# AdaLN block: tanh recurrence, second norm and gated recurrent feed-forward

A Trainium2 kernel in Tile, and a series of changes to it. Each change is traced through the code, then its result is given.

The kernel cuts each of the eight sequences into `J = 16` chunks of `L = 64` steps and advances all 128 chunks together, keeping normalised inputs in `T` and hidden states in `H`. A warm-up over the last 56 steps estimates each chunk's end state in `E`; a second sweep starts from these states, and `compare` sets a flag that makes a `tc.If` block redo everything chunk by chunk when the ends differ by more than `TOL`. TensorE runs matmuls and transposes into eight PSUM banks (tags `mm` 3, `rec` 2, `gate` 3), ScalarE the activations and most evacuations, VectorE the norms, and GpSimd the `pow` and some adds. `Behind` carries 32 items, four groups of eight batches, through projection, second norm, gates and output, while the generators `gate_tables` and `weights` prepare tables and transposed weights between steps. Tile derives the semaphores from the order in which the code accesses the tiles, and gives pool slots at first write.

## The reference

~~~python
import numpy as np
import jax
import jax.numpy as jnp
def _softmax(x, axis=-1):
    return jax.nn.softmax(x, axis=axis)
def _gelu(x):
    return jax.nn.gelu(x, approximate=True)
def _silu(x):
    return jax.nn.silu(x)
def _sigmoid(x):
    return jax.nn.sigmoid(x)
def _layernorm(x, axis=-1, eps=1e-05):
    m = jnp.mean(x, axis=axis, keepdims=True)
    v = jnp.var(x, axis=axis, keepdims=True)
    return (x - m) / jnp.sqrt(v + eps)
def _scatter_add(tgt, idx, src, axis=0):
    return tgt.at[idx].add(src)
def _segment_sum(src, seg, n):
    return jax.ops.segment_sum(src, seg, n)
kernel_name = 'mk_adaln_d1_jaxref_r4_bd4b18'
def setup_inputs(seed: int=0):
    np.random.seed(seed)
    _w = jnp.asarray
    def _L0_attn_setup():
        import jax, jax.numpy as jnp
        import numpy as np
        LN_EPS = 1e-05
        key = jax.random.key(seed)
        ks = jax.random.split(key, 4)
        B_, S, D = (32, 256, 256)
        return {'x': jax.random.normal(ks[0], (B_, S, D), dtype=jnp.float32), 'A': jax.random.normal(ks[1], (D, D), dtype=jnp.float32) * 0.01, 'B': jax.random.normal(ks[2], (D, D), dtype=jnp.float32) * 0.01, 'C': jax.random.normal(ks[3], (D, D), dtype=jnp.float32) * 0.01, 'gamma': jnp.ones((D,), dtype=jnp.float32), 'beta': jnp.zeros((D,), dtype=jnp.float32)}
    _L0_attn_in = _L0_attn_setup()
    def _L0_ffn_setup():
        import jax, jax.numpy as jnp
        import numpy as np
        from jax import lax
        T, B, I, M, O = (64, 64, 256, 256, 256)
        def _xavier(key, shape):
            fan_out, fan_in = shape
            limit = float(np.sqrt(6.0 / (fan_in + fan_out)))
            return jax.random.uniform(key, shape, jnp.float32, -limit, limit)
        key = jax.random.key(seed)
        ks = jax.random.split(key, 9)
        x = jax.random.normal(ks[0], (T, B, I), jnp.float32)
        return {'x': x, 'wf': _xavier(ks[1], (M, I)), 'uf': _xavier(ks[2], (M, M)), 'bf': jnp.zeros((M,), jnp.float32), 'wi': _xavier(ks[3], (M, I)), 'ui': _xavier(ks[4], (M, M)), 'bi': jnp.zeros((M,), jnp.float32), 'wc': _xavier(ks[5], (M, I)), 'uc': _xavier(ks[6], (M, M)), 'bc': jnp.zeros((M,), jnp.float32), 'wo': _xavier(ks[7], (O, I)), 'uo': _xavier(ks[8], (O, M)), 'bo': jnp.zeros((O,), jnp.float32), 'in_c': jnp.zeros((M,), jnp.float32)}
    _L0_ffn_in = _L0_ffn_setup()
    _L0_c = _w((lambda *s: np.random.randn(*s).astype(np.float32) * 0.05)(8, 256))
    _L0_wmod = _w((lambda *s: np.random.randn(*s).astype(np.float32) * 0.05)(256, 6 * 256) * 256 ** (-0.5))
    _d = {'L0_attn_x': _L0_attn_in['x'], 'L0_attn_A': _L0_attn_in['A'], 'L0_attn_B': _L0_attn_in['B'], 'L0_attn_C': _L0_attn_in['C'], 'L0_attn_gamma': _L0_attn_in['gamma'], 'L0_attn_beta': _L0_attn_in['beta'], 'L0_ffn_wf': _L0_ffn_in['wf'], 'L0_ffn_uf': _L0_ffn_in['uf'], 'L0_ffn_bf': _L0_ffn_in['bf'], 'L0_ffn_wi': _L0_ffn_in['wi'], 'L0_ffn_ui': _L0_ffn_in['ui'], 'L0_ffn_bi': _L0_ffn_in['bi'], 'L0_ffn_wc': _L0_ffn_in['wc'], 'L0_ffn_uc': _L0_ffn_in['uc'], 'L0_ffn_bc': _L0_ffn_in['bc'], 'L0_ffn_wo': _L0_ffn_in['wo'], 'L0_ffn_uo': _L0_ffn_in['uo'], 'L0_ffn_bo': _L0_ffn_in['bo'], 'L0_ffn_in_c': _L0_ffn_in['in_c'], 'L0_c': _L0_c, 'L0_wmod': _L0_wmod}
    _x0 = _d['L0_attn_x']
    _d['L0_attn_x'] = jax.random.normal(jax.random.fold_in(jax.random.key(seed), 1), (8, 1024, 256), dtype=_x0.dtype)
    del _x0
    return _d
def reference(L0_attn_x, L0_attn_A, L0_attn_B, L0_attn_C, L0_attn_gamma, L0_attn_beta, L0_ffn_wf, L0_ffn_uf, L0_ffn_bf, L0_ffn_wi, L0_ffn_ui, L0_ffn_bi, L0_ffn_wc, L0_ffn_uc, L0_ffn_bc, L0_ffn_wo, L0_ffn_uo, L0_ffn_bo, L0_ffn_in_c, L0_c, L0_wmod):
    def _L0_attn_ref(x, A, B, C, gamma, beta):
        import jax, jax.numpy as jnp
        import numpy as np
        LN_EPS = 1e-05
        batch, seq_len, d = x.shape
        xb = jnp.einsum('bsd,ed->sbe', x, B)
        def step(h, xb_t):
            h = jnp.tanh(h @ A.T + xb_t)
            y = h @ C.T
            return (h, y)
        h0 = jnp.zeros((batch, d), dtype=x.dtype)
        _, ys = jax.lax.scan(step, h0, xb)
        out = jnp.transpose(ys, (1, 0, 2)) + x
        mu = jnp.mean(out, axis=-1, keepdims=True)
        var = jnp.mean(jnp.square(out - mu), axis=-1, keepdims=True)
        return (out - mu) * jax.lax.rsqrt(var + LN_EPS) * gamma + beta
    def _L0_ffn_ref(x, wf, uf, bf, wi, ui, bi, wc, uc, bc, wo, uo, bo, in_c):
        import jax, jax.numpy as jnp
        import numpy as np
        from jax import lax
        T, B, I, M, O = (64, 64, 256, 256, 256)
        def _xavier(key, shape):
            fan_out, fan_in = shape
            limit = float(np.sqrt(6.0 / (fan_in + fan_out)))
            return jax.random.uniform(key, shape, jnp.float32, -limit, limit)
        batch = x.shape[1]
        c0 = jnp.broadcast_to(in_c, (batch, in_c.shape[0]))
        def step(c, xt):
            ft = jax.nn.sigmoid(xt @ wf.T + c @ uf.T + bf)
            it = jax.nn.sigmoid(xt @ wi.T + c @ ui.T + bi)
            gt = jnp.tanh(xt @ wc.T + c @ uc.T + bc)
            c = ft * c + it * gt
            return (c, None)
        c_final, _ = lax.scan(step, c0, x)
        h = jnp.tanh(jnp.einsum('tbi,oi->tbo', x, wo) + c_final @ uo.T + bo)
        return h
    x = L0_attn_x
    mod = (_silu(L0_c) @ L0_wmod).reshape(L0_c.shape[0], 6, 1, -1)
    sa, ca, ga, sb, cb, gb = (mod[:, 0], mod[:, 1], mod[:, 2], mod[:, 3], mod[:, 4], mod[:, 5])
    ga = (2 * (ga >= 0) - 1) * jnp.maximum(jnp.abs(ga), 0.25)
    gb = (2 * (gb >= 0) - 1) * jnp.maximum(jnp.abs(gb), 0.25)
    h = _layernorm(x, axis=-1) * (1 + ca) + sa
    x = x + ga * _L0_attn_ref(h, L0_attn_A, L0_attn_B, L0_attn_C, L0_attn_gamma, L0_attn_beta)
    h = _layernorm(x, axis=-1) * (1 + cb) + sb
    x = x + gb * _L0_ffn_ref(h, L0_ffn_wf, L0_ffn_uf, L0_ffn_bf, L0_ffn_wi, L0_ffn_ui, L0_ffn_bi, L0_ffn_wc, L0_ffn_uc, L0_ffn_bc, L0_ffn_wo, L0_ffn_uo, L0_ffn_bo, L0_ffn_in_c)
    return x
_drawn_inputs = setup_inputs
def setup_inputs(seed=0):
    import zlib
    import numpy as np
    out = dict(_drawn_inputs(seed))
    spreads = {'L0_attn_gamma': (1.0, 0.2),
     'L0_attn_beta': (0.0, 0.36),
     'L0_ffn_bf': (0.0, 0.8),
     'L0_ffn_bi': (0.0, 0.8),
     'L0_ffn_bc': (0.0, 0.657),
     'L0_ffn_bo': (0.0, 0.489),
     'L0_ffn_in_c': (0.0, 0.8)}
    factors = {'L0_attn_A': 8.0,
     'L0_attn_B': 8.0,
     'L0_attn_C': 8.0,
     'L0_ffn_wf': 2.867,
     'L0_ffn_uf': 5.144,
     'L0_ffn_ui': 4.082}
    for name, (base, spread) in spreads.items():
        noise = np.random.default_rng([zlib.crc32(name.encode()), seed]).standard_normal(out[name].shape)
        drawn = base * np.exp(spread * noise) if base else spread * noise
        out[name] = jnp.asarray(drawn.astype(out[name].dtype))
    for name, factor in factors.items():
        out[name] = (out[name] * factor).astype(out[name].dtype)
    return out
~~~

## The kernel

This version passes the check below.

~~~python
from collections import deque
from contextlib import ExitStack
import concourse.bass as bass
import concourse.tile as tile
from concourse import mybir
from concourse.masks import make_identity
from concourse._compat import with_exitstack
F32 = mybir.dt.float32
I32 = mybir.dt.int32
AF = mybir.ActivationFunctionType
ALU = mybir.AluOpType
AX = mybir.AxisListType
PSUM = bass.MemoryType.PSUM
DRAM = bass.MemoryType.DRAM
P = 128
NB = 8
S = 1024
D = 256
KC = D // P
J = 16
L = S // J
WARM = 56
UNIT = 8
GROUP = 16
NGROUP = L // GROUP
TOL = 2.0 ** -20
EPS = 1e-5
FLOOR = 0.25
@with_exitstack
def adaln_kernel(
    ctx: ExitStack,
    tc: tile.TileContext,
    x: bass.AP,
    A: bass.AP,
    B: bass.AP,
    C: bass.AP,
    gamma: bass.AP,
    beta: bass.AP,
    wf: bass.AP,
    uf: bass.AP,
    bf: bass.AP,
    wi: bass.AP,
    ui: bass.AP,
    bi: bass.AP,
    wc: bass.AP,
    uc: bass.AP,
    bc: bass.AP,
    wo: bass.AP,
    uo: bass.AP,
    bo: bass.AP,
    in_c: bass.AP,
    c: bass.AP,
    wmod: bass.AP,
    out: bass.AP,
):
    nc = tc.nc
    ctx.enter_context(tc.manual_schedule())
    const = ctx.enter_context(tc.tile_pool(name="const", bufs=1))
    big = ctx.enter_context(tc.tile_pool(name="big", bufs=1))
    ld = ctx.enter_context(tc.tile_pool(name="ld", bufs=6))
    late = ctx.enter_context(tc.tile_pool(name="late", bufs=1))
    gates_p = ctx.enter_context(tc.tile_pool(name="gates_p", bufs=5))
    cpool = ctx.enter_context(tc.tile_pool(name="cpool", bufs=2))
    small = ctx.enter_context(tc.tile_pool(name="small", bufs=3))
    dram = ctx.enter_context(tc.tile_pool(name="dram", bufs=1, space=DRAM))
    psum = ctx.enter_context(tc.tile_pool(name="psum", bufs=3, space=PSUM))
    def bank(shape, name, tag="mm", bufs=3):
        n = 1
        for v in shape[1:]:
            n *= v
        t = psum.tile([P, 512], F32, tag=tag, name=name, bufs=bufs)[: shape[0], :n]
        if len(shape) == 3:
            t = t.rearrange("p (a b) -> p a b", a=shape[1])
        return t
    def rec_bank(wide=False):
        return bank([P, KC, NB * J], "rec", *(("mm", 3) if wide else ("rec", 2)))
    def load_tile(name):
        return ld.tile([P, 2, D], F32, tag="ld", name=name)
    T = big.tile([P, KC, NB, L * J], F32, name="T")
    H = big.tile([P, KC, NB, L * J], F32, name="H")
    E = big.tile([P, KC, NB, J + 1], F32, name="E")
    def at_step(s):
        return slice(s * J, (s + 1) * J)
    ident = const.tile([P, P], F32, name="ident")
    make_identity(nc, ident)
    mhalf = const.tile([P, 4], F32, name="mhalf")
    nc.gpsimd.memset(mhalf, -0.5)
    ones = const.tile([P, 1], F32, name="ones")
    nc.gpsimd.memset(ones, 1.0)
    nc.gpsimd.memset(E, 0.0)
    wT = {n: const.tile([P, KC, D], F32, name=f"{n}T") for n in
          ("A", "B", "C", "wf", "uf", "wi", "ui", "wc", "uc", "wo", "uo")}
    bias = {n: const.tile([P, KC], F32, name=f"{n}_col") for n in ("bf", "bi", "bc", "in_c")}
    first = {n: const.tile([P, KC], F32, name=f"{n}_first") for n in ("bf", "bi", "bc")}
    bo_bc = const.tile([P, D], F32, name="bo_bc")
    mods = const.tile([P, 4, NB], F32, name="mods")
    gg = const.tile([P, NB, D], F32, name="gg")
    gbeta = const.tile([P, NB, D], F32, name="gbeta")
    gb = const.tile([P, NB, D], F32, name="gb")
    scT = const.tile([P, KC, NB], F32, name="scT")
    scR = const.tile([P, KC, P], F32, name="scR")
    rows = dram.tile([3, NB * D], F32, name="rows")
    h1_rows = dram.tile([NB, S, D], F32, name="h1_rows")
    def unit_rows(t, b, u):
        return t[b].rearrange("(j s) d -> s j d", j=J)[u * UNIT : (u + 1) * UNIT]
    def by_step(t):
        return t.rearrange("b (j s) d -> (b j) s d", j=J)
    def x_place(u):
        spots = {2: (0, 2), 3: (0, 3), 4: (1, 3)}
        if u in (0, 1):
            return [gates_p.tile([P, 2, D], F32, tag="gate", name=f"x{u}") for _ in range(4)]
        if u in spots:
            k, pair = spots[u]
            t = H[:, k, :, pair * 2 * P : (pair + 1) * 2 * P]
        else:
            t = {5: gg, 6: gbeta, 7: gb}[u]
        return [t[:, :4, :], t[:, 4:, :]]
    def load_mod(col, queue):
        w = load_tile(f"wm_{col}")
        queue.dma_start(w, wmod[:, col * D : (col + 1) * D].rearrange("(k p) j -> p k j", p=P))
        return w
    def load_weight(src, name, queue):
        w = load_tile(f"{name}_nat")
        queue.dma_start(w, src.rearrange("(o p) i -> p o i", p=P))
        return w
    def silu_c():
        pair = load_tile("c_sb")
        c_sb, sig = pair[:NB, 0, :], pair[:NB, 1, :]
        nc.scalar.dma_start(c_sb, c)
        return c_sb, sig
    def silu_t(c_sb, sig):
        nc.scalar.activation(sig, c_sb, AF.Sigmoid)
        nc.vector.tensor_tensor(sig, c_sb, sig, ALU.mult)
        ps = bank([P, KC, NB], "scT_ps")
        for k in range(KC):
            nc.tensor.transpose(ps[:, k, :], sig[:, k * P : (k + 1) * P], ident[:NB, :NB])
        nc.scalar.copy(scT, ps)
        nc.vector.tensor_copy(
            scR.rearrange("p k (b j) -> p k b j", b=NB),
            ps.unsqueeze(3).to_broadcast([P, KC, NB, J]),
        )
    def mod_rows(w, i):
        ps = bank([P, D], f"row_ps_{i}", "gate")
        for k in range(KC):
            nc.tensor.matmul(ps, scR[:, k, :], w[:, k, :], start=(k == 0), stop=(k == KC - 1))
        if i == 0:
            nc.scalar.copy(row_mod[:, 0, :], ps)
        else:
            nc.scalar.add(row_mod[:, 1, :], ps, 1.0)
    def mod_cols(w, i, j0):
        ps = bank([P, 2, NB], f"mod_ps_{i}", "gate")
        for o in range(KC):
            for k in range(KC):
                nc.tensor.matmul(
                    ps[:, o, :], w[:, k, o * P : (o + 1) * P], scT[:, k, :],
                    start=(k == 0), stop=(k == KC - 1),
                )
            if o == KC - 1:
                dst = mods[:, j0 + 2 * i : j0 + 2 * i + 2, :]
                if i == 0:
                    nc.scalar.copy(dst, ps)
                else:
                    nc.scalar.add(dst, ps, 1.0)
            yield 4
    def gate_rows(wa, wb, gm):
        ps = bank([NB, 2, D], "gate_ps", "gate")
        for g, w in enumerate((wa, wb)):
            for k in range(KC):
                nc.tensor.matmul(
                    ps[:, g, :], scT[:, k, :], w[:, k, :], start=(k == 0), stop=(k == KC - 1)
                )
        sgn, mag = load_tile("sgn")[:NB, :, :], load_tile("mag")[:NB, :, :]
        nc.vector.tensor_scalar(sgn, ps, 0.0, 2.0, ALU.is_ge, ALU.mult)
        nc.vector.tensor_scalar(sgn, sgn, -1.0, None, ALU.add)
        yield
        nc.vector.tensor_tensor(mag, sgn, ps, ALU.mult)
        yield
        nc.vector.scalar_tensor_tensor(mag, mag, FLOOR, sgn, ALU.max, ALU.mult)
        yield
        for i in range(2):
            nc.vector.tensor_tensor(sgn[:, i, :], mag[:, 0, :], gm[:, i, :], ALU.mult)
        for i, src in enumerate((sgn[:, 0, :], sgn[:, 1, :], mag[:, 1, :])):
            nc.sync.dma_start(rows[i].rearrange("(b d) -> b d", b=NB), src)
    def spread(i):
        dst = (gbeta, gg, gb)[i]
        nc.sync.dma_start(dst.rearrange("p b d -> p (b d)"), rows[(1, 0, 2)[i]].partition_broadcast(P))
    def transposed(name, w, tag, copy=None):
        ps = bank([P, KC, D], f"{name}_ps", tag)
        for k in range(KC):
            for o in range(KC):
                nc.tensor.transpose(
                    ps[:, k, o * P : (o + 1) * P], w[:, o, k * P : (k + 1) * P], ident
                )
            if k == KC - 1:
                (copy or nc.scalar.copy)(wT[name], ps)
            yield 2
    def whole(parts):
        for _ in parts:
            pass
    def first_bias():
        for n, w in (("bf", "uf"), ("bi", "ui"), ("bc", "uc")):
            ps = bank([P, KC], f"{n}_ps", "gate")
            for m in range(KC):
                for k in range(KC):
                    nc.tensor.matmul(
                        ps[:, m : m + 1], wT[w][:, k, m * P : (m + 1) * P],
                        bias["in_c"][:, k : k + 1], start=(k == 0), stop=(k == KC - 1),
                    )
            for m in range(KC):
                nc.scalar.activation(
                    first[n][:, m : m + 1], ps[:, m : m + 1], AF.Identity,
                    bias=bias[n][:, m : m + 1],
                )
            yield 8
    def stats(dst, src, tag):
        st = small.tile([P, 6], F32, tag=f"st{tag}", name=f"st{tag}")
        nc.vector.bn_stats(st, src)
        nc.vector.bn_aggr(dst, st)
    def rstd_of(mv, n, tag):
        v = small.tile([P, n], F32, tag=f"v{tag}", name=f"v{tag}")
        nc.vector.tensor_scalar(v, mv[:, :, 1], EPS, None, ALU.add)
        r = small.tile([P, n], F32, tag=f"r{tag}", name=f"r{tag}", bufs=6)
        nc.gpsimd.tensor_tensor(r, v, mhalf[:, :n], ALU.pow)
        return r
    class FirstNorm:
        def __init__(self, keep=False):
            self.keep, self.tiles, self.ends, self.known, self.tp = keep, [], {}, {}, {}
        def load(self, s0, t):
            n = t.shape[1]
            nc.sync.dma_start(t, by_step(x)[:, s0 : s0 + n, :])
            self.tiles += [(s0 + q, t[:, q, :]) for q in range(n)]
            if self.keep:
                self.ends[s0 + n - 1] = (s0, t)
        def load_unit(self, u):
            for i, t in enumerate(x_place(u)):
                self.load(u * UNIT + i * t.shape[1], t)
        def measure(self, i):
            if i >= len(self.tiles):
                return
            n = 2 if i < 4 else 4
            if i % n == 0:
                self.mv = small.tile([P, 4, 2], F32, tag="mv1", name="mv1")[:, :n, :]
            stats(self.mv[:, i % n, :], self.tiles[i][1], "1")
            if i % n == n - 1:
                r = rstd_of(self.mv, n, "1")
                for q in range(n):
                    self.known[i - i % n + q] = (self.mv[:, q, 0:1], r[:, q : q + 1])
        def shift(self, i):
            if i >= len(self.tiles):
                return
            row, (m, r) = self.tiles[i][1], self.known.pop(i)
            nc.vector.scalar_tensor_tensor(
                row, row, m, row_mod[:, 1, :], ALU.subtract, ALU.mult
            )
            nc.vector.scalar_tensor_tensor(row, row, r, row_mod[:, 0, :], ALU.mult, ALU.add)
            if self.tiles[i][0] in self.ends:
                s0, t = self.ends[self.tiles[i][0]]
                nc.sync.dma_start(by_step(h1_rows)[:, s0 : s0 + t.shape[1], :], t)
        def turn(self, i):
            if i >= len(self.tiles):
                return
            tp = self.tp[i] = bank([P, KC, P], "tp1", "gate")
            for k in range(KC):
                nc.tensor.transpose(
                    tp[:, k, :], self.tiles[i][1][:, k * P : (k + 1) * P], ident
                )
        def place(self, i):
            if i in self.tp:
                nc.scalar.copy(T[:, :, :, at_step(self.tiles[i][0])], split(self.tp.pop(i)))
    def seed_b(s, wide=False):
        ps = rec_bank(wide)
        for k in range(KC):
            for m in range(KC):
                nc.tensor.matmul(
                    ps[:, m, :], wT["B"][:, k, m * P : (m + 1) * P], T[:, k, :, at_step(s)],
                    start=(k == 0 and m == 0), stop=False, skip_group_check=True,
                )
        return ps
    def seed_h(s):
        ps = rec_bank()
        nc.scalar.copy(split(ps), H[:, :, :, at_step(s)])
        return ps
    def split(ps):
        return ps.rearrange("p k (b j) -> p k b j", b=NB)
    def keep_b(ps, s):
        nc.scalar.copy(H[:, :, :, at_step(s)], split(ps))
    def add_a(ps, src):
        for k in range(KC):
            for m in range(KC):
                nc.tensor.matmul(
                    ps[:, m, :], wT["A"][:, k, m * P : (m + 1) * P], src[:, k, :, :],
                    start=False, stop=(k == KC - 1), skip_group_check=True,
                )
    starts, ends = E[:, :, :, 0:J], E[:, :, :, 1 : J + 1]
    class Sweep:
        def __init__(self, keep, direct=0):
            self.keep, self.direct, self.src, self.ps = keep, direct, starts, {}
        def seed(self, s):
            if s < L and s not in self.ps:
                self.ps[s] = seed_b(s) if s < self.direct else seed_h(s)
        def step(self, s):
            ps = self.ps.pop(s)
            add_a(ps, self.src)
            self.seed(s + 1)
            if self.keep:
                dst = H[:, :, :, at_step(s)]
            elif s == L - 1:
                dst = ends
            else:
                dst = split(load_tile("h")[:, :, : NB * J])
            nc.scalar.activation(dst, split(ps), AF.Tanh)
            self.src = dst
    class Behind:
        def __init__(self):
            self.xt, self.py, self.r3, self.po, self.pre, self.o = {}, {}, {}, {}, {}, {}
            self.ct, self.ut, self.h1 = {}, {}, {}
        def at(self, i):
            g, b = divmod(i, NB)
            return g, b, slice(g * 2 * P, (g + 1) * 2 * P)
        def load(self, i, pool=None):
            g, b, _ = self.at(i)
            for name, to, src in (("xt", self.xt, x), ("h1", self.h1, h1_rows)):
                if pool is None:
                    t = to[i] = load_tile(name)
                else:
                    t = to[i] = pool.tile([P, 2, D], F32, tag="gate", name=name)
                for q in range(2):
                    nc.sync.dma_start(t[:, q, :], unit_rows(src, b, 2 * g + q))
        def add_beta(self, i):
            g, b, _ = self.at(i)
            nc.gpsimd.tensor_tensor(
                self.xt[i], self.xt[i],
                gbeta[:, b, :].unsqueeze(1).to_broadcast([P, 2, D]), ALU.add,
            )
        def project(self, i, halves=(0, 1)):
            g, b, _ = self.at(i)
            py = bank([P, len(halves), D], "py")
            self.py[i, halves] = py
            for n, q in enumerate(halves):
                cq = slice((2 * g + q) * P, (2 * g + q + 1) * P)
                for k in range(KC):
                    nc.tensor.matmul(
                        py[:, n, :], H[:, k, b, cq], wT["C"][:, k, :],
                        start=(k == 0), stop=(k == KC - 1),
                    )
        def norms(self, i, halves=(0, 1)):
            g, b, cols = self.at(i)
            py, xt, h1 = self.py.pop((i, halves)), self.xt[i], self.h1[i]
            n = len(halves)
            nc.vector.tensor_tensor(py, py, h1[:, halves[0] : halves[0] + n, :], ALU.add)
            mv = small.tile([P, 2, 2], F32, tag="mv2", name="mv2")[:, :n, :]
            for m in range(n):
                stats(mv[:, m, :], py[:, m, :], "2")
            r = rstd_of(mv, n, "2")
            for m, q in enumerate(halves):
                nc.vector.scalar_tensor_tensor(
                    T[:, q, b, cols], py[:, m, :], mv[:, m, 0:1], gg[:, b, :],
                    ALU.subtract, ALU.mult,
                )
            mv3 = small.tile([P, 2, 2], F32, tag="mv3", name="mv3")[:, :n, :]
            for m, q in enumerate(halves):
                row = xt[:, q, :] if halves == (0,) else H[:, q, b, cols]
                nc.vector.scalar_tensor_tensor(
                    row, T[:, q, b, cols], r[:, m : m + 1], xt[:, q, :], ALU.mult, ALU.add
                )
                stats(mv3[:, m, :], row, "3")
            r3 = rstd_of(mv3, n, "3")
            nmr = small.tile([P, 2], F32, tag="nmr", name="nmr", bufs=6)[:, :n]
            for m, q in enumerate(halves):
                nc.vector.tensor_scalar(
                    nmr[:, m : m + 1], mv3[:, m, 0:1], r3[:, m : m + 1], -1.0, ALU.mult, ALU.mult
                )
                self.r3[i, q] = (nmr[:, m : m + 1], r3[:, m : m + 1])
        def second_rows(self, i):
            g, b, cols = self.at(i)
            for q in range(2):
                nmr, r3 = self.r3.pop((i, q))
                nc.scalar.activation(
                    T[:, q, b, cols], H[:, q, b, cols], AF.Identity, bias=nmr, scale=r3
                )
        def second(self, i):
            g, b, cols = self.at(i)
            tp = bank([P, KC, 2 * P], "tp2")
            for q in range(2):
                for k in range(KC):
                    nc.tensor.transpose(
                        tp[:, k, q * P : (q + 1) * P],
                        T[:, q, b, g * 2 * P + k * P : g * 2 * P + (k + 1) * P], ident,
                    )
            for k in range(KC):
                nc.scalar.activation(
                    T[:, k, b, cols], tp[:, k, :], AF.Identity,
                    bias=mods[:, k, b : b + 1], scale=mods[:, 2 + k, b : b + 1],
                )
        names = (("i", "wi", "ui", "bi", AF.Sigmoid), ("g", "wc", "uc", "bc", AF.Tanh),
                 ("f", "wf", "uf", "bf", AF.Sigmoid))
        def gates_x(self, i, which):
            g, b, cols = self.at(i)
            for n, w, u, bs, func in (self.names[q] for q in which):
                pre = self.pre[i, n] = bank([P, KC, 2 * P], f"p{n}", "gate")
                for m in range(KC):
                    for k in range(KC):
                        nc.tensor.matmul(
                            pre[:, m, :], wT[w][:, k, m * P : (m + 1) * P], T[:, k, b, cols],
                            start=(m == 0 and k == 0), stop=(b == 0 and k == KC - 1),
                            skip_group_check=True,
                        )
        def gates_c(self, i):
            g, b, cols = self.at(i)
            if b == 0:
                self.ct[g] = cpool.tile([P, KC, 2 * P], F32, tag="c", name="ct")
            ct, act = self.ct[g], {}
            for n, w, u, bs, func in self.names:
                pre = self.pre.pop((i, n))
                if b > 0:
                    for m in range(KC):
                        for k in range(KC):
                            nc.tensor.matmul(
                                pre[:, m, :], wT[u][:, k, m * P : (m + 1) * P], ct[:, k, :],
                                start=False, stop=True, skip_group_check=True,
                            )
                act[n] = gates_p.tile([P, KC, 2 * P], F32, tag="gate", name=f"g{n}")
                col = (first if b == 0 else bias)[bs]
                for m in range(KC):
                    nc.scalar.activation(
                        act[n][:, m, :], pre[:, m, :], func, bias=col[:, m : m + 1]
                    )
            nc.gpsimd.tensor_tensor(act["i"], act["i"], act["g"], ALU.mult)
            if b == 0:
                for m in range(KC):
                    nc.vector.scalar_tensor_tensor(
                        ct[:, m, :], act["f"][:, m, :], bias["in_c"][:, m : m + 1],
                        act["i"][:, m, :], ALU.mult, ALU.add,
                    )
            else:
                nc.vector.tensor_tensor(act["f"], act["f"], ct, ALU.mult)
                nc.vector.tensor_tensor(ct, act["f"], act["i"], ALU.add)
        def last_c(self, g):
            ct = self.ct.pop(g)
            pu = bank([P, 2, D], "pu")
            for q in range(2):
                for k in range(KC):
                    nc.tensor.matmul(
                        pu[:, q, :], ct[:, k, q * P : (q + 1) * P], wT["uo"][:, k, :],
                        start=(k == 0), stop=(k == KC - 1),
                    )
            ut = self.ut[g] = late.tile([P, 2, D], F32, tag="ut", name="ut")
            nc.vector.tensor_tensor(ut, pu, bo_bc.unsqueeze(1).to_broadcast([P, 2, D]), ALU.add)
        def out_mm(self, i, tag="mm", split=False):
            g, b, cols = self.at(i)
            po = None
            for q in range(2):
                cq = slice((2 * g + q) * P, (2 * g + q + 1) * P)
                if po is None or split:
                    po = bank([P, 2, D], "po", tag if q == 0 else "mm")
                self.po[i, q] = po
                for k in range(KC):
                    nc.tensor.matmul(
                        po[:, q, :], T[:, k, b, cq], wT["wo"][:, k, :],
                        start=(k == 0), stop=(k == KC - 1),
                    )
        def out_add(self, i):
            g, b, cols = self.at(i)
            po = [self.po.pop((i, q)) for q in range(2)]
            o = self.o[i] = load_tile("o")
            for q in range(2) if po[0] is not po[1] else [slice(0, 2)]:
                src = po[0] if po[0] is po[1] else po[q]
                nc.vector.tensor_tensor(o[:, q], src[:, q], self.ut[g][:, q], ALU.add)
                nc.scalar.activation(o[:, q], o[:, q], AF.Tanh)
        def out_tail(self, i):
            g, b, cols = self.at(i)
            o = self.o.pop(i)
            last = i == NGROUP * NB - 1
            for q in range(2) if last else [slice(0, 2)]:
                row = gb[:, b, :]
                if not last:
                    row = row.unsqueeze(1).to_broadcast([P, 2, D])
                nc.vector.tensor_tensor(o[:, q], o[:, q], row, ALU.mult)
                add = nc.vector if last else nc.gpsimd
                add.tensor_tensor(H[:, q, b, cols], H[:, q, b, cols], o[:, q], ALU.add)
                for h in (q,) if last else range(2):
                    queue = nc.scalar if last and h else nc.sync
                    queue.dma_start(unit_rows(out, b, 2 * g + h), H[:, h, b, cols])
        def run(self, sweep=None, make=None, compare=None):
            n = NGROUP * NB
            lag = 3
            steps = deque(range(GROUP, L)) if sweep is not None else ()
            checks = []
            def step():
                if steps:
                    s = steps.popleft()
                    sweep.step(s)
                    if s == L - 1:
                        checks.append(compare())
            def have(i):
                return 0 <= i < n
            if sweep is None:
                self.load(0)
                self.add_beta(0)
            for t in range(n + lag + NB + 2):
                j, o = t - lag, t - lag - NB
                for check in checks:
                    next(check, None)
                later = have(t + 1) and (sweep is None or t + 1 >= lag)
                if later:
                    self.load(t + 1)
                if have(j):
                    self.gates_c(j)
                early = sweep is not None and t < lag
                if not early:
                    if have(t):
                        self.project(t)
                    step()
                else:
                    step()
                    self.project(t, (1,))
                    nc.gpsimd.tensor_copy(H[:, 0, self.at(t)[1], self.at(t)[2]], self.xt[t][:, 0, :])
                    self.norms(t, (1,))
                    step()
                    make(6 if t < lag - 1 else 99)
                    if have(j + 1):
                        self.gates_x(j + 1, (0,))
                    step()
                    if have(t - 1):
                        self.second_rows(t - 1)
                    make(6)
                    if have(j + 1):
                        self.gates_x(j + 1, (1,))
                    step()
                    if have(t - 1):
                        self.second(t - 1)
                    make(4)
                if have(j + 1):
                    self.gates_x(j + 1, (2,) if early else (0, 1, 2))
                if have(t) and not early:
                    self.norms(t)
                wait = j >= 0 and j % NB == 0
                if have(t - 1) and not early:
                    self.second_rows(t - 1)
                    if not wait:
                        self.second(t - 1)
                last = t == n + lag - 1
                if have(o):
                    if t < n + lag:
                        self.out_mm(o)
                    if wait and have(t - 1):
                        self.second(t - 1)
                    self.out_add(o)
                elif wait and have(t - 1):
                    self.second(t - 1)
                if last:
                    self.out_mm(o + 1, "gate")
                if have(j) and j % NB == NB - 1:
                    self.last_c(j // NB)
                if have(o + 1) and t >= n + lag - 1:
                    if not last:
                        self.out_mm(o + 1, "gate" if t % 2 else "mm", split=o + 2 == n)
                if have(o - 1):
                    self.out_tail(o - 1)
                if later:
                    self.add_beta(t + 1)
                if not early:
                    step()
    c_sb, sig = silu_c()
    norm = FirstNorm(True)
    wm = [load_mod(0, nc.scalar), load_mod(1, nc.scalar)]
    x1 = x_place(1)
    norm.load(UNIT, x1[0])
    nat = {n: load_weight(w, n, nc.sync) for n, w in (("B", B), ("A", A))}
    for q in range(1, 4):
        norm.load(UNIT + 2 * q, x1[q])
    for u in range(2, UNIT):
        norm.load_unit(u)
    silu_t(c_sb, sig)
    row_mod = late.tile([P, 2, D], F32, tag="ut", name="row_mod")
    norm.measure(0)
    norm.measure(1)
    for i in range(2):
        mod_rows(wm[i], i)
    whole(transposed("B", nat["B"], "mm", nc.vector.tensor_copy))
    for i in range(2):
        norm.shift(i)
        norm.turn(i)
        norm.place(i)
    norm.measure(2)
    norm.measure(3)
    whole(transposed("A", nat["A"], "mm"))
    def gate_tables():
        wa, wb = load_mod(2, nc.sync), load_mod(5, nc.sync)
        gm = load_tile("gm")[:NB, :, :]
        nc.sync.dma_start(gm[:, 0, :], gamma.partition_broadcast(NB))
        nc.sync.dma_start(gm[:, 1, :], beta.partition_broadcast(NB))
        nc.sync.dma_start(bo_bc, bo.partition_broadcast(P))
        for n, v in (("bf", bf), ("bi", bi), ("bc", bc), ("in_c", in_c)):
            nc.sync.dma_start(bias[n], v.rearrange("(k p) -> p k", p=P))
        yield
        yield
        for _ in gate_rows(wa, wb, gm):
            yield
    def weights():
        todo = [("C", C), ("wi", wi), ("wc", wc), ("wf", wf), (3, None), (4, None),
                ("ui", ui), ("uc", uc), ("uf", uf), (None, None), ("wo", wo), ("uo", uo)]
        ahead, done = deque(), 0
        def fetch():
            while todo and len(ahead) < 4:
                n, w = todo.pop(0)
                if n is None:
                    ahead.append((n, None))
                elif w is None:
                    ahead.append((n, load_mod(n, nc.sync)))
                else:
                    ahead.append((n, load_weight(w, n, nc.sync)))
        fetch()
        yield 0
        while ahead:
            n, w = ahead.popleft()
            done += 1
            if n is None:
                parts = first_bias()
            elif n in (3, 4):
                parts = mod_cols(w, n - 3, 0)
            else:
                parts = transposed(
                    n, w, "gate", nc.scalar.copy
                )
            yield from parts
            fetch()
    def make(records):
        while records > 0:
            n = next(made, None)
            if n is None:
                return
            records -= n
    tables, made = gate_tables(), weights()
    def ahead(i):
        norm.shift(i + 4)
        norm.measure(i + 8)
    ps = {}
    for i in range(2):
        s = L - WARM + i
        ps[s] = seed_b(s, True)
        keep_b(ps[s], s)
        norm.shift(i + 2)
        norm.turn(i + 2)
        norm.measure(i + 4)
    norm.measure(6)
    norm.measure(7)
    sweep = Sweep(True, direct=L - WARM)
    src = None
    for s in range(L - WARM, L):
        m = s - (L - WARM)
        cur = ps.pop(s)
        if src is not None:
            add_a(cur, src)
        if m == 2 * UNIT:
            norm.load_unit(0)
        src = ends if s == L - 1 else H[:, :, :, at_step(s % (L - WARM))]
        nc.scalar.activation(src, split(cur), AF.Tanh)
        norm.place(m + 2)
        norm.place(m + 3)
        ahead(m)
        if s + 2 < L:
            ps[s + 2] = seed_b(s + 2, True)
            keep_b(ps[s + 2], s + 2)
        else:
            sweep.seed(s + 2 - L)
        norm.turn(m + 4)
        if s >= 33 and s % 3 == 0:
            next(tables, None)
    for _ in tables:
        pass
    behind = Behind()
    for s in range(GROUP):
        sweep.step(s)
        norm.place(WARM + 2 + s)
        norm.place(WARM + 3 + s)
        ahead(WARM + s)
        norm.turn(WARM + 4 + s)
        if s == 0:
            next(made)
        if s == 5:
            behind.load(0, gates_p)
            behind.load(1, gates_p)
            behind.add_beta(0)
            behind.add_beta(1)
        if s == 1:
            for i in range(3):
                spread(i)
        if s == UNIT - 1:
            make(4)
        if s >= UNIT:
            if s in (8, 10, 12):
                behind.project(s // 2 - 4, (0,))
                behind.norms(s // 2 - 4, (0,))
            else:
                make(6)
        if s == 9:
            behind.load(2)
            behind.add_beta(2)
    flag = const.tile([1, 1], I32, name="flag")
    def compare():
        diff, near = load_tile("diff"), load_tile("near")
        diff, near = (
            t.rearrange("p k d -> p (k d)")[:, : KC * NB * J].rearrange("p (a j) -> p a j", j=J)
            for t in (diff, near)
        )
        nc.vector.tensor_tensor(
            diff, H[:, :, :, at_step(L - 1)].rearrange("p k b j -> p (k b) j"),
            E[:, :, :, 1:].rearrange("p k b j -> p (k b) j"), ALU.subtract,
        )
        nc.vector.tensor_scalar(near, diff, TOL, None, ALU.is_le)
        nc.vector.scalar_tensor_tensor(near, diff, -TOL, near, ALU.is_ge, ALU.mult)
        count = small.tile([P, 1], F32, tag="count", name="count")
        nc.vector.tensor_reduce(count, near, AX.XY, ALU.add)
        yield
        total = bank([1, 1], "total")
        nc.tensor.matmul(total, count, ones, start=True, stop=True)
        nc.vector.tensor_scalar(flag, total, float(P * KC * NB * J), None, ALU.not_equal)
    behind.run(sweep, make, compare)
    again = nc.values_load(flag[0:1, 0:1], min_val=0, max_val=1)
    with tc.If(again != 0):
        row_mod = late.tile([P, 2, D], F32, tag="ut", name="row_mod")
        for i in range(2):
            mod_rows(load_mod(i, nc.sync), i)
        for u in range(L // UNIT):
            redo = FirstNorm()
            for q in range(0, UNIT, 2):
                redo.load(u * UNIT + q, load_tile("xs"))
            for i in range(UNIT):
                redo.measure(i)
            for i in range(UNIT):
                redo.shift(i)
                redo.turn(i)
                redo.place(i)
            for s in range(u * UNIT, (u + 1) * UNIT):
                keep_b(seed_b(s), s)
        for keep in (False, True):
            with tc.For_i(0, 1 if keep else J - 1, 1):
                again_sweep = Sweep(keep)
                again_sweep.seed(0)
                for s in range(L):
                    again_sweep.step(s)
        Behind().run()
_INS = ['L0_attn_x', 'L0_attn_A', 'L0_attn_B', 'L0_attn_C', 'L0_attn_gamma', 'L0_attn_beta',
        'L0_ffn_wf', 'L0_ffn_uf', 'L0_ffn_bf', 'L0_ffn_wi', 'L0_ffn_ui', 'L0_ffn_bi',
        'L0_ffn_wc', 'L0_ffn_uc', 'L0_ffn_bc', 'L0_ffn_wo', 'L0_ffn_uo', 'L0_ffn_bo',
        'L0_ffn_in_c', 'L0_c', 'L0_wmod']
_OUTS = [((NB, S, D), 'float32')]
def kernel(**inputs):
    import numpy as _np
    import concourse.bacc as _bacc
    import concourse.tile as _tile
    from concourse import mybir as _mybir
    from concourse.bass_utils import run_bass_kernel_spmd as _run
    nc = _bacc.Bacc("TRN2", target_bir_lowering=False, num_devices=1)
    arrays, args = {}, []
    for name in _INS:
        a = _np.ascontiguousarray(inputs[name])
        arrays[f"in_{name}_dram"] = a
        args.append(nc.dram_tensor(f"in_{name}_dram", a.shape, _mybir.dt.from_np(a.dtype), kind="ExternalInput").ap())
    for i, (shape, dtype) in enumerate(_OUTS):
        dt = _mybir.dt.from_np(_np.dtype(dtype))
        args.append(nc.dram_tensor(f"out_{i}_dram", shape, dt, kind="ExternalOutput").ap())
    with _tile.TileContext(nc) as tc:
        adaln_kernel(tc, *args)
    r = _run(nc, [arrays], core_ids=[0])
    got = tuple(r.results[0][f"out_{i}_dram"] for i in range(len(_OUTS)))
    return got[0]
~~~

## The check

Each version is built for the chip and then run in the instruction-level simulator with its race detector on. The run must end, and the outputs must be finite and agree with the reference within bounds. A version can fail by a data race (a PSUM bank conflict among them), a semaphore race, a deadlock, NaN or inf, wrong values, a read of memory that it has not written, or a refusal by the build. The simulator fills memory that was never written with NaN and refuses most reads of bytes that still belong to an earlier tile. Tile gives a tile its slot at its first write; tiles of one tag take their slots in the order in which the code first writes them, while other ready work may be reordered; a deadlock over slots is found when the kernel is built.

## Change 1, to the kernel above

~~~diff
--- before.py
+++ after.py
@@ -155,13 +155,12 @@
                     ps[:, o, :], w[:, k, o * P : (o + 1) * P], scT[:, k, :],
                     start=(k == 0), stop=(k == KC - 1),
                 )
-            if o == KC - 1:
-                dst = mods[:, j0 + 2 * i : j0 + 2 * i + 2, :]
-                if i == 0:
-                    nc.scalar.copy(dst, ps)
-                else:
-                    nc.scalar.add(dst, ps, 1.0)
             yield 4
+        dst = mods[:, j0 + 2 * i : j0 + 2 * i + 2, :]
+        if i == 0:
+            nc.scalar.copy(dst, ps)
+        else:
+            nc.scalar.add(dst, ps, 1.0)
     def gate_rows(wa, wb, gm):
         ps = bank([NB, 2, D], "gate_ps", "gate")
         for g, w in enumerate((wa, wb)):
@@ -191,9 +190,8 @@
                 nc.tensor.transpose(
                     ps[:, k, o * P : (o + 1) * P], w[:, o, k * P : (k + 1) * P], ident
                 )
-            if k == KC - 1:
-                (copy or nc.scalar.copy)(wT[name], ps)
             yield 2
+        (copy or nc.scalar.copy)(wT[name], ps)
     def whole(parts):
         for _ in parts:
             pass
@@ -394,9 +392,9 @@
                 )
         names = (("i", "wi", "ui", "bi", AF.Sigmoid), ("g", "wc", "uc", "bc", AF.Tanh),
                  ("f", "wf", "uf", "bf", AF.Sigmoid))
-        def gates_x(self, i, which):
+        def gates_x(self, i):
             g, b, cols = self.at(i)
-            for n, w, u, bs, func in (self.names[q] for q in which):
+            for n, w, u, bs, func in self.names:
                 pre = self.pre[i, n] = bank([P, KC, 2 * P], f"p{n}", "gate")
                 for m in range(KC):
                     for k in range(KC):
@@ -501,8 +499,7 @@
                 j, o = t - lag, t - lag - NB
                 for check in checks:
                     next(check, None)
-                later = have(t + 1) and (sweep is None or t + 1 >= lag)
-                if later:
+                if have(t + 1):
                     self.load(t + 1)
                 if have(j):
                     self.gates_c(j)
@@ -517,23 +514,18 @@
                     nc.gpsimd.tensor_copy(H[:, 0, self.at(t)[1], self.at(t)[2]], self.xt[t][:, 0, :])
                     self.norms(t, (1,))
                     step()
-                    make(6 if t < lag - 1 else 99)
-                    if have(j + 1):
-                        self.gates_x(j + 1, (0,))
+                    make(6)
                     step()
                     if have(t - 1):
                         self.second_rows(t - 1)
-                    make(6)
-                    if have(j + 1):
-                        self.gates_x(j + 1, (1,))
+                        make(2)
+                        self.second(t - 1)
+                    else:
+                        make(6)
                     step()
-                    if have(t - 1):
-                        self.second(t - 1)
-                    make(4)
+                    make(6 if t < lag - 1 else 99)
                 if have(j + 1):
-                    self.gates_x(j + 1, (2,) if early else (0, 1, 2))
-                if have(t) and not early:
-                    self.norms(t)
+                    self.gates_x(j + 1)
                 wait = j >= 0 and j % NB == 0
                 if have(t - 1) and not early:
                     self.second_rows(t - 1)
@@ -557,7 +549,9 @@
                         self.out_mm(o + 1, "gate" if t % 2 else "mm", split=o + 2 == n)
                 if have(o - 1):
                     self.out_tail(o - 1)
-                if later:
+                if have(t) and not early:
+                    self.norms(t)
+                if have(t + 1):
                     self.add_beta(t + 1)
                 if not early:
                     step()
@@ -621,7 +615,7 @@
                 parts = mod_cols(w, n - 3, 0)
             else:
                 parts = transposed(
-                    n, w, "gate", nc.scalar.copy
+                    n, w, "gate", nc.scalar.copy if done < 4 else nc.vector.tensor_copy
                 )
             yield from parts
             fetch()
@@ -676,6 +670,9 @@
         norm.place(WARM + 3 + s)
         ahead(WARM + s)
         norm.turn(WARM + 4 + s)
+        if s == UNIT:
+            for i in range(3):
+                spread(i)
         if s == 0:
             next(made)
         if s == 5:
@@ -683,9 +680,6 @@
             behind.load(1, gates_p)
             behind.add_beta(0)
             behind.add_beta(1)
-        if s == 1:
-            for i in range(3):
-                spread(i)
         if s == UNIT - 1:
             make(4)
         if s >= UNIT:
~~~

The change moves PSUM evacuations past the last yields, issues `gates_x` whole, moves `norms` after `out_tail`, loads and adds beta for every `t + 1`, and moves `spread` to `s == UNIT`. Two things are to be checked: whether `gbeta` holds its spread rows before each `behind.add_beta` reads it, and whether the `xt` rows that `norms(i, (0,))` produced survive until `run` copies them into `H`.

`spread(i)` fills `gbeta` at step 8 now, while `behind.add_beta(0)` and `behind.add_beta(1)` stay at `s == 5`. At step 5 `gbeta` still holds the normalised rows of unit 6 from `x_place`, so both adds take written but wrong rows. In `run`, `self.load(t + 1)` at `t` 0 and 1 replaces `self.xt[1]` and `self.xt[2]` by fresh `x` rows before `nc.gpsimd.tensor_copy` reads them, so the rows of `norms` for half 0 are lost there. Both faults only spoil numbers; neither stops the run.

The moved evacuation is what stops the run. `next(made)` at `s == 0` takes `yield 0`, and `make(4)` at step 7 takes the two `yield 2` of `C`. The copy into `wT["C"]` now follows the second yield, so it is issued only when `make(6)` resumes the generator at step 9.

At step 8 `behind.project` already reads `wT["C"][:, k, :]`. No earlier line writes that tile, and the later copy is ordered behind this read. The matmul reads memory never written, before `run` begins and before any output is compared.

Verdict: it reads memory that it has not written, or goes out of bounds.

Result: the version read memory that it had not written, or went out of bounds.

~~~text
RuntimeError: Attempt to read data for sbuf tensor CT_98 (id: 14) accessed memory that's uninitialized
~~~

## Change 2, to the kernel above

~~~diff
--- before.py
+++ after.py
@@ -25,6 +25,7 @@
 NGROUP = L // GROUP
 TOL = 2.0 ** -20
 EPS = 1e-5
+IDLE = 3
 FLOOR = 0.25
 @with_exitstack
 def adaln_kernel(
@@ -81,6 +82,13 @@
     E = big.tile([P, KC, NB, J + 1], F32, name="E")
     def at_step(s):
         return slice(s * J, (s + 1) * J)
+    idle = gates_p.tile([P, 2, D], F32, tag="gate", name="idle")
+    nc.vector.memset(idle[:, 0, :], 0.0)
+    idle_ps = bank([P, D], "idle_ps", "rec", 2)
+    def idle_mm():
+        nc.tensor.matmul(idle_ps, idle[:, 0, :P], idle[:, 0, :], start=True, stop=True)
+    for _ in range(IDLE):
+        idle_mm()
     ident = const.tile([P, P], F32, name="ident")
     make_identity(nc, ident)
     mhalf = const.tile([P, 4], F32, name="mhalf")
@@ -134,11 +142,12 @@
         ps = bank([P, KC, NB], "scT_ps")
         for k in range(KC):
             nc.tensor.transpose(ps[:, k, :], sig[:, k * P : (k + 1) * P], ident[:NB, :NB])
-        nc.scalar.copy(scT, ps)
+        idle_mm()
         nc.vector.tensor_copy(
             scR.rearrange("p k (b j) -> p k b j", b=NB),
             ps.unsqueeze(3).to_broadcast([P, KC, NB, J]),
         )
+        nc.scalar.copy(scT, ps)
     def mod_rows(w, i):
         ps = bank([P, D], f"row_ps_{i}", "gate")
         for k in range(KC):
@@ -563,28 +572,31 @@
                     step()
     c_sb, sig = silu_c()
     norm = FirstNorm(True)
-    wm = [load_mod(0, nc.scalar), load_mod(1, nc.scalar)]
     x1 = x_place(1)
+    wm = [load_mod(0, nc.sync), load_mod(1, nc.scalar)]
     norm.load(UNIT, x1[0])
-    nat = {n: load_weight(w, n, nc.sync) for n, w in (("B", B), ("A", A))}
-    for q in range(1, 4):
+    nat = {"B": load_weight(B, "B", nc.sync)}
+    norm.load(UNIT + 2, x1[1])
+    nat["A"] = load_weight(A, "A", nc.sync)
+    for q in range(2, 4):
         norm.load(UNIT + 2 * q, x1[q])
     for u in range(2, UNIT):
         norm.load_unit(u)
     silu_t(c_sb, sig)
     row_mod = late.tile([P, 2, D], F32, tag="ut", name="row_mod")
-    norm.measure(0)
-    norm.measure(1)
+    for i in range(2):
+        norm.measure(i)
     for i in range(2):
         mod_rows(wm[i], i)
-    whole(transposed("B", nat["B"], "mm", nc.vector.tensor_copy))
+    for n in ("B", "A"):
+        whole(transposed(n, nat[n], "mm"))
     for i in range(2):
         norm.shift(i)
+        norm.measure(2 + i)
         norm.turn(i)
         norm.place(i)
-    norm.measure(2)
-    norm.measure(3)
-    whole(transposed("A", nat["A"], "mm"))
+    norm.measure(4)
+    norm.measure(5)
     def gate_tables():
         wa, wb = load_mod(2, nc.sync), load_mod(5, nc.sync)
         gm = load_tile("gm")[:NB, :, :]
@@ -639,24 +651,27 @@
     for i in range(2):
         s = L - WARM + i
         ps[s] = seed_b(s, True)
+        if i == 0:
+            src = H[:, :, :, at_step(0)]
+            nc.scalar.activation(src, split(ps[s]), AF.Tanh)
         keep_b(ps[s], s)
         norm.shift(i + 2)
-        norm.turn(i + 2)
-        norm.measure(i + 4)
-    norm.measure(6)
-    norm.measure(7)
+        norm.measure(i + 6)
+        if i == 0:
+            norm.turn(2)
     sweep = Sweep(True, direct=L - WARM)
-    src = None
     for s in range(L - WARM, L):
         m = s - (L - WARM)
         cur = ps.pop(s)
-        if src is not None:
-            add_a(cur, src)
         if m == 2 * UNIT:
             norm.load_unit(0)
-        src = ends if s == L - 1 else H[:, :, :, at_step(s % (L - WARM))]
-        nc.scalar.activation(src, split(cur), AF.Tanh)
-        norm.place(m + 2)
+        if m > 0:
+            add_a(cur, src)
+            src = ends if s == L - 1 else H[:, :, :, at_step(s % (L - WARM))]
+            nc.scalar.activation(src, split(cur), AF.Tanh)
+        norm.turn(m + 3)
+        if m == 0:
+            norm.place(2)
         norm.place(m + 3)
         ahead(m)
         if s + 2 < L:
@@ -664,7 +679,6 @@
             keep_b(ps[s + 2], s + 2)
         else:
             sweep.seed(s + 2 - L)
-        norm.turn(m + 4)
         if s >= 33 and s % 3 == 0:
             next(tables, None)
     for _ in tables:
@@ -672,10 +686,9 @@
     behind = Behind()
     for s in range(GROUP):
         sweep.step(s)
-        norm.place(WARM + 2 + s)
+        norm.turn(WARM + 3 + s)
         norm.place(WARM + 3 + s)
         ahead(WARM + s)
-        norm.turn(WARM + 4 + s)
         if s == 0:
             next(made)
         if s == 5:
~~~

The change adds idle matmuls on `idle` and `idle_ps`, reorders the startup loads and transposes, and takes the first tanh and the `turn` calls at different points. Two things are to be checked: whether `idle` and `idle_ps` give up their slots to the later tiles of their tags, and whether every row is shifted, turned and placed in `T` before `seed_b` reads its step.

`idle` takes one of the five `gate` slots of `gates_p`, and the four `x1` tiles take the rest. Its last reader is the `idle_mm()` in `silu_t`. The next tiles of the tag are the four `x0` tiles at `m == 2 * UNIT`, when `idle` and all `x1` rows have no access left. `idle_ps` takes one of two `rec` banks, and its last write is that same matmul. The next `rec` tiles are the two from `sweep.seed` at `m` 54 and 55, since `seed_b(s, True)` uses `mm`. Both slots are given up.

Row `i` of `norm.tiles` is step `8 + i` up to row 55. Rows 0 and 1 are shifted, turned and placed before the seeding loop reads steps 8 and 9. Row 2 is turned in that loop and placed at `m` 0, before `seed_b` reads step 10.

After that `ahead(m)` shifts row `m + 4`, the next iteration turns and places it, and `seed_b(s + 2, True)` needs only row `m + 2`. Rows 56 to 63, steps 0 to 7, follow the same count: row 56 is placed at `m` 53 and `sweep.seed` reads it at `m` 54. Every read finds its row.

Verdict: it passes the check.

Result: the version passed the check.

## Change 3, on top of change 2

~~~diff
--- before.py
+++ after.py
@@ -246,7 +246,7 @@
         def measure(self, i):
             if i >= len(self.tiles):
                 return
-            n = 2 if i < 4 else 4
+            n = 2 if i < UNIT else 4
             if i % n == 0:
                 self.mv = small.tile([P, 4, 2], F32, tag="mv1", name="mv1")[:, :n, :]
             stats(self.mv[:, i % n, :], self.tiles[i][1], "1")
@@ -595,8 +595,6 @@
         norm.measure(2 + i)
         norm.turn(i)
         norm.place(i)
-    norm.measure(4)
-    norm.measure(5)
     def gate_tables():
         wa, wb = load_mod(2, nc.sync), load_mod(5, nc.sync)
         gm = load_tile("gm")[:NB, :, :]
@@ -654,9 +652,12 @@
         if i == 0:
             src = H[:, :, :, at_step(0)]
             nc.scalar.activation(src, split(ps[s]), AF.Tanh)
+        if i == 1:
+            norm.place(2)
         keep_b(ps[s], s)
         norm.shift(i + 2)
-        norm.measure(i + 6)
+        norm.measure(2 * i + 4)
+        norm.measure(2 * i + 5)
         if i == 0:
             norm.turn(2)
     sweep = Sweep(True, direct=L - WARM)
@@ -670,8 +671,6 @@
             src = ends if s == L - 1 else H[:, :, :, at_step(s % (L - WARM))]
             nc.scalar.activation(src, split(cur), AF.Tanh)
         norm.turn(m + 3)
-        if m == 0:
-            norm.place(2)
         norm.place(m + 3)
         ahead(m)
         if s + 2 < L:
~~~

The change measures the first eight rows in pairs, moves the measuring of rows 4 and 5 into the two-step seeding loop, and moves `norm.place(2)` there. Two things are to be checked: whether the three `mv1` slots are each free of pending `shift` reads when a later pair takes them, and whether `norm.place(2)` follows `norm.turn(2)` and precedes the `seed_b` that reads that step.

`mv1` comes from `small` with three slots, and each slot is released after the `shift` calls that read its means. On the main path `shift` runs between the pairs, so each later pair finds a free slot. The block under `tc.If(again != 0)` differs: it calls `redo.measure(i)` for all eight rows before the first `redo.shift(i)`. With `n = 2 if i < UNIT else 4` these are four `mv1` tiles, where 2 + 2 + 4 rows made three.

Pairs 0 to 2 fill the three slots. The `bn_aggr` of row 6 needs a fourth and waits for pair 0. Pair 0 is released by the shifts of rows 0 and 1, which stand later on VectorE. The kernel is under `tc.manual_schedule()`, and the Trainium skill's page "PSUM — Partial Sum Buffer" calls VectorE's queue strict FIFO, so they cannot pass. The unit's four `xs` tiles stay held, two loads of the next unit take the other `ld` slots, and its third load waits too.

`norm.place(2)` runs at `i == 1`, after `norm.turn(2)` at `i == 0` and before step 10 is seeded at `m` 0, which is in order. The circle over `mv1` remains, and it is found at build even if the branch is never taken.

Verdict: it deadlocks.

Result: the version deadlocked.

~~~text
DeadlockException: Deadlock detected!
Tile xs_5592 (needed by I-5593, InstDMACopy from kernel.py::239) is waiting for a slot of tag 'ld' of pool 'ld' (bufs=6); all of that tag's slots are held by xs_5440, xs_5442, xs_5444, xs_5446, xs_5588, xs_5590.
Tile mv1_5481 (needed by I-5484, InstBNStatsAggregate from kernel.py::227) is waiting for a slot of tag 'mv1' (without tag= or offset=, a tile's tag is its name) of pool 'small' (bufs=3); all of that tag's slots are held by mv1_5448, mv1_5459, mv1_5470.
If the tiles on a line above must be live at the same time, raise bufs= for their tag or give some of them another tag.
  line 776, in kernel: with _tile.TileContext(nc) as tc:
~~~

## Change 4, on top of change 2

~~~diff
--- before.py
+++ after.py
@@ -663,15 +663,13 @@
     for s in range(L - WARM, L):
         m = s - (L - WARM)
         cur = ps.pop(s)
+        if src is not None:
+            add_a(cur, src)
         if m == 2 * UNIT:
             norm.load_unit(0)
-        if m > 0:
-            add_a(cur, src)
-            src = ends if s == L - 1 else H[:, :, :, at_step(s % (L - WARM))]
-            nc.scalar.activation(src, split(cur), AF.Tanh)
-        norm.turn(m + 3)
-        if m == 0:
-            norm.place(2)
+        src = ends if s == L - 1 else H[:, :, :, at_step(s % (L - WARM))]
+        nc.scalar.activation(src, split(cur), AF.Tanh)
+        norm.place(m + 2)
         norm.place(m + 3)
         ahead(m)
         if s + 2 < L:
~~~

The change makes the warm-up loop run `add_a` whenever `src` is set, run the tanh at every step, and call `norm.place(m + 2)` where `norm.turn(m + 3)` stood. Two things are to be checked: whether the `src` that the first `add_a` reads is the state preceding that step, and whether every row has been turned into `norm.tp` before `place` must fill `T` for `seed_b`.

`src` is set in the seeding loop at `i == 0` to `H[:, :, :, at_step(0)]`, the tanh of step 8's own bank. At `m` 0 `cur` is that same bank, so `if src is not None` holds and `add_a(cur, src)` adds the product of A with step 8's own result. That is not the preceding state. The bytes are written, however, and the chain only forms the warm-up's estimate of `E`, so this fault stops nothing.

`norm.turn(m + 3)` stood in the loop and is gone. Before the loop only rows 0, 1 and 2 are turned. `place` acts only under `if i in self.tp`, so at `m` 0 `norm.place(m + 2)` fills step 10 from row 2 and `norm.place(m + 3)` does nothing for row 3.

At `m` 0 `seed_b(s + 2, True)` reads step 10, which is filled. At `m` 1 it reads step 11, row 3. `T` has no other writer up to this point, because `x_place` keeps its rows in other tiles. The matmul in `seed_b` takes `T[:, k, :, at_step(s)]` from bytes never written, at the loop's second iteration.

Verdict: it reads memory that it has not written, or goes out of bounds.

Result: the version read memory that it had not written, or went out of bounds.

~~~text
RuntimeError: Attempt to read data for sbuf tensor T_83 (id: 6) accessed memory that's uninitialized
~~~

## Change 5, on top of change 2

~~~diff
--- before.py
+++ after.py
@@ -246,9 +246,9 @@
         def measure(self, i):
             if i >= len(self.tiles):
                 return
-            n = 2 if i < 4 else 4
+            n = 2 if i < UNIT else 4
             if i % n == 0:
-                self.mv = small.tile([P, 4, 2], F32, tag="mv1", name="mv1")[:, :n, :]
+                self.mv = small.tile([P, 4, 2], F32, tag="mv1", name="mv1", bufs=6)[:, :n, :]
             stats(self.mv[:, i % n, :], self.tiles[i][1], "1")
             if i % n == n - 1:
                 r = rstd_of(self.mv, n, "1")
@@ -584,19 +584,18 @@
         norm.load_unit(u)
     silu_t(c_sb, sig)
     row_mod = late.tile([P, 2, D], F32, tag="ut", name="row_mod")
-    for i in range(2):
-        norm.measure(i)
+    norm.measure(0)
+    norm.measure(1)
     for i in range(2):
         mod_rows(wm[i], i)
-    for n in ("B", "A"):
-        whole(transposed(n, nat[n], "mm"))
+    whole(transposed("B", nat["B"], "mm", nc.vector.tensor_copy))
     for i in range(2):
         norm.shift(i)
-        norm.measure(2 + i)
         norm.turn(i)
         norm.place(i)
-    norm.measure(4)
-    norm.measure(5)
+    norm.measure(2)
+    norm.measure(3)
+    whole(transposed("A", nat["A"], "mm"))
     def gate_tables():
         wa, wb = load_mod(2, nc.sync), load_mod(5, nc.sync)
         gm = load_tile("gm")[:NB, :, :]
@@ -654,9 +653,12 @@
         if i == 0:
             src = H[:, :, :, at_step(0)]
             nc.scalar.activation(src, split(ps[s]), AF.Tanh)
+        if i == 1:
+            norm.place(2)
         keep_b(ps[s], s)
         norm.shift(i + 2)
-        norm.measure(i + 6)
+        norm.measure(2 * i + 4)
+        norm.measure(2 * i + 5)
         if i == 0:
             norm.turn(2)
     sweep = Sweep(True, direct=L - WARM)
@@ -670,8 +672,6 @@
             src = ends if s == L - 1 else H[:, :, :, at_step(s % (L - WARM))]
             nc.scalar.activation(src, split(cur), AF.Tanh)
         norm.turn(m + 3)
-        if m == 0:
-            norm.place(2)
         norm.place(m + 3)
         ahead(m)
         if s + 2 < L:
~~~

The change measures the first eight rows in pairs with six `mv1` slots, puts the `A` transpose after the first two rows, and moves `norm.place(2)` into the seeding loop. Two things are to be checked: whether `known` holds each row's mean and `rstd` before `shift` pops it, and whether `T` holds row 2 before the `seed_b` that reads its step.

`measure` now works in pairs for rows 0 to 7 and in fours from row 8, a number that both divide, so no group straddles the switch. Rows 0 and 1 are measured before their shifts, and rows 2 and 3 before the seeding loop, which shifts 2 and 3. The loop measures rows 4 to 7, and `ahead` shifts them at `m` 0 to 3. Row 8 is shifted at `m` 4, after `ahead` at `m` 0 to 3 measured rows 8 to 11. Each `known.pop(i)` finds its entry. In the `tc.If` block eight rows are measured before any shift, which takes four `mv1` tiles; the tag has six slots.

Row 2 is shifted and turned at `i` 0 of the seeding loop. `norm.place(2)` at `i == 1` copies its `tp1` bank into `T` at step 10. `seed_b(s + 2, True)` reads step 10 first at `m` 0, after that.

`A` is transposed after the first two rows, and `add_a` reads `wT["A"]` first at `m` 1. The moved transpose is complete in the written order, so Tile makes that read wait for it.

Verdict: it passes the check.

Result: the version passed the check.

## Change 6, to the kernel above

~~~diff
--- before.py
+++ after.py
@@ -155,13 +155,12 @@
                     ps[:, o, :], w[:, k, o * P : (o + 1) * P], scT[:, k, :],
                     start=(k == 0), stop=(k == KC - 1),
                 )
-            if o == KC - 1:
-                dst = mods[:, j0 + 2 * i : j0 + 2 * i + 2, :]
-                if i == 0:
-                    nc.scalar.copy(dst, ps)
-                else:
-                    nc.scalar.add(dst, ps, 1.0)
             yield 4
+        dst = mods[:, j0 + 2 * i : j0 + 2 * i + 2, :]
+        if i == 0:
+            nc.scalar.copy(dst, ps)
+        else:
+            nc.scalar.add(dst, ps, 1.0)
     def gate_rows(wa, wb, gm):
         ps = bank([NB, 2, D], "gate_ps", "gate")
         for g, w in enumerate((wa, wb)):
~~~

The change moves the copy of `ps` into `mods` in `mod_cols` from before the last yield to after it. Two things are to be checked: whether the copy is issued before `second` reads `mods`, and whether the `gate` bank held by `ps` is released without waiting on work that follows later `gate` tiles needing its slot.

`mod_cols` is resumed by `make`, so the copy now waits for the next resumption. The yields run 2, 2 for each of `C`, `wi`, `wc` and `wf`, then 4, 4 for each of the two modulation columns. `make(4)` at step 7 uses up `C`; `make(6)` at steps 9 and 11 uses up `wi`, `wc` and `wf`. At step 13 the first column's 4 + 4 is drawn. Step 14 resumes with its copy into `mods` and draws the second column's 4 + 4. Step 15 resumes with the second copy. `second` is first called in `run` at `t` 1, after the whole `GROUP` loop, so both halves of `mods` are written before it.

The `gate` tag has three banks. The first `ps` is held from step 13 to the start of `make(6)` at step 14, and the second from there to `make(6)` at step 15. Between yield and copy only `sweep.step` issues PSUM work, and its banks carry the tag `rec`. `norm.turn` returns at once there, since its index exceeds the 64 rows.

The copy is the first thing done on resumption, ahead of any new `gate` tile, so the held bank waits on nothing behind it.

Verdict: it passes the check.

Result: the version passed the check.

## Change 7, to the kernel above

~~~diff
--- before.py
+++ after.py
@@ -676,6 +676,9 @@
         norm.place(WARM + 3 + s)
         ahead(WARM + s)
         norm.turn(WARM + 4 + s)
+        if s == UNIT:
+            for i in range(3):
+                spread(i)
         if s == 0:
             next(made)
         if s == 5:
@@ -683,9 +686,6 @@
             behind.load(1, gates_p)
             behind.add_beta(0)
             behind.add_beta(1)
-        if s == 1:
-            for i in range(3):
-                spread(i)
         if s == UNIT - 1:
             make(4)
         if s >= UNIT:
~~~

The change moves the three `spread` calls in the `GROUP` loop from `s == 1` to `s == UNIT`. Two things are to be checked: whether `gbeta` holds the spread beta rows when `behind.add_beta` first reads it, and whether `gg` is written by `spread` after its use as storage for `x` ends and before `behind.norms` reads it.

`gbeta` is written by `spread(i)` with `i` 0, now at step 8 of the `GROUP` loop. `behind.add_beta(0)` and `behind.add_beta(1)` remain at `s == 5`. Before the spread `gbeta` serves as storage: `x_place` gives it to unit 6, and `shift` has normalised those eight rows in place during the warm-up. At step 5 `gbeta[:, b, :]` for `b` 0 and 1 is thus the normalised input of steps 48 and 49, in place of the gated beta row. The memory is written, so the read is legal, and Tile orders the later spread behind it.

`xt[0]` and `xt[1]` therefore hold `x` plus a foreign row. In this loop only `behind.add_beta(2)` at `s == 9` follows the spread. `norms` and the `nc.gpsimd.tensor_copy` in `run` carry the two bad items into `H`, steps 0 to 15 of every chunk of batches 0 and 1, and `gates_c` takes their effect through `ct` to the other batches of group 0.

`gg` holds unit 5, rows 32 to 39, which are shifted and turned within the warm-up loop. At step 8 its spread stands ahead of `behind.norms` in the same iteration, so that use is in order. The output differs from the reference through `gbeta` alone.

Verdict: it gives wrong values.

Result: the version gave wrong values.

~~~text
output 0 (8, 1024, 256): relative error 2.443e-01 (under 2e-2 is asked for); farthest at (0, 770, 178): 6.98514461517334 for 1.790463924407959
~~~

## Change 8, on top of change 2

~~~diff
--- before.py
+++ after.py
@@ -246,9 +246,9 @@
         def measure(self, i):
             if i >= len(self.tiles):
                 return
-            n = 2 if i < 4 else 4
+            n = 2 if i < UNIT else 4
             if i % n == 0:
-                self.mv = small.tile([P, 4, 2], F32, tag="mv1", name="mv1")[:, :n, :]
+                self.mv = small.tile([P, 4, 2], F32, tag="mv1", name="mv1", bufs=6)[:, :n, :]
             stats(self.mv[:, i % n, :], self.tiles[i][1], "1")
             if i % n == n - 1:
                 r = rstd_of(self.mv, n, "1")
@@ -595,8 +595,6 @@
         norm.measure(2 + i)
         norm.turn(i)
         norm.place(i)
-    norm.measure(4)
-    norm.measure(5)
     def gate_tables():
         wa, wb = load_mod(2, nc.sync), load_mod(5, nc.sync)
         gm = load_tile("gm")[:NB, :, :]
@@ -654,9 +652,12 @@
         if i == 0:
             src = H[:, :, :, at_step(0)]
             nc.scalar.activation(src, split(ps[s]), AF.Tanh)
+        if i == 1:
+            norm.place(2)
         keep_b(ps[s], s)
         norm.shift(i + 2)
-        norm.measure(i + 6)
+        norm.measure(2 * i + 4)
+        norm.measure(2 * i + 5)
         if i == 0:
             norm.turn(2)
     sweep = Sweep(True, direct=L - WARM)
@@ -670,8 +671,6 @@
             src = ends if s == L - 1 else H[:, :, :, at_step(s % (L - WARM))]
             nc.scalar.activation(src, split(cur), AF.Tanh)
         norm.turn(m + 3)
-        if m == 0:
-            norm.place(2)
         norm.place(m + 3)
         ahead(m)
         if s + 2 < L:
~~~

The change measures the first eight rows in pairs, gives `mv1` six slots, and moves the measuring of rows 4 and 5 and `norm.place(2)` into the seeding loop. Two things are to be checked: whether `norm.place(2)` finds its `tp1` bank turned and fills `T` before `seed_b` reads that step, and whether each pair's entries are in `known` before `shift` pops them.

`norm.turn(2)` runs at `i == 0` of the seeding loop, after `norm.shift(i + 2)` has finished row 2, and puts its transposes in one of three `gate` banks. No other `gate` tile is written before `norm.place(2)` at `i == 1`, which finds 2 in `self.tp` and copies the bank into `T` at step 10. `seed_b(s + 2, True)` reads step 10 first at `m` 0. Row 3 is turned and placed at `m` 0, and step 11 is read at `m` 1.

`known` gets rows 0 and 1 before the first shift, and rows 2 and 3 from `norm.measure(2 + i)`, before the seeding loop shifts those rows. That loop measures 4 and 5 at `i` 0 and 6 and 7 at `i` 1, and `ahead` shifts them at `m` 0 to 3. Rows 8 to 11 form one group, complete after `ahead(3)`, and row 8 is shifted at `m` 4.

The `tc.If` block measures eight rows before its first shift. That is four `mv1` tiles in six slots, and the next unit's tiles follow shifts already issued, so no slot waits on later work.

Verdict: it passes the check.

Result: the version passed the check.
